# A change to a kernel

A Trainium2 kernel in Tile for eight cores. Each change is traced through the code before it is run; then its result is given, and at the end why.

## The inputs

From the reference program:

~~~python
kernel_name = 'mk_flamingo_gated_d1_seqx_r4_a2100c'
~~~

The reference program's inputs, by name, type and shape, before any split over the cores:

~~~text
x: bfloat16 [32, 128, 512]
ctx_512: bfloat16 [32, 128, 128]
g_xattn: bfloat16 [1]
g_ffn: bfloat16 [1]
L0_ffn_Wr: bfloat16 [512, 7]
L0_ffn_br: bfloat16 [7]
L0_ffn_gate_bias: bfloat16 [7]
L0_ffn_Wup: bfloat16 [7, 512, 512]
L0_ffn_bup: bfloat16 [7, 512]
L0_ffn_Wgate: bfloat16 [7, 512, 512]
L0_ffn_bgate: bfloat16 [7, 512]
L0_ffn_Wdown: bfloat16 [7, 512, 512]
L0_ffn_bdown: bfloat16 [7, 512]
L0_ffn_Wsu: bfloat16 [512, 512]
L0_ffn_bsu: bfloat16 [512]
L0_ffn_Wsg: bfloat16 [512, 512]
L0_ffn_bsg: bfloat16 [512]
L0_ffn_Wsd: bfloat16 [512, 512]
L0_ffn_bsd: bfloat16 [512]
~~~

## The kernel

This version passes the check below.

~~~python
from contextlib import ExitStack
import concourse.bass as bass
import concourse.tile as tile
from concourse import dve_ops, mybir
from concourse.libnrt import PhysicalAddress, logical_to_physical_core_id
from concourse.replica_groups import get_dma_mask_from_physical
F32 = mybir.dt.float32
BF16 = mybir.dt.bfloat16
I32 = mybir.dt.int32
U32 = mybir.dt.uint32
U16 = mybir.dt.uint16
ACTF = mybir.ActivationFunctionType
ALU = mybir.AluOpType
AX = mybir.AxisListType
NB = 4
E = 7
def input_shard_spec():
    ax = ("core_a", "core_b", "hbm")
    return {"x": (ax, None, None), "ctx_512": (ax, None, None)}
KLIM = 200.0
def rsqrt(nc, pool, var, n, tag, res):
    v = pool.tile([128, n], F32, name=f"rs_v{tag}")
    y = pool.tile([128, n], F32, name=f"rs_y{tag}")
    t = pool.tile([128, n], F32, name=f"rs_t{tag}")
    res.append(y)
    nc.vector.tensor_scalar(out=v[:], in0=var, scalar1=1e-5, scalar2=None, op0=ALU.add)
    yield
    nc.vector.tensor_scalar(
        out=y[:].bitcast(I32), in0=v[:].bitcast(I32), scalar1=1, scalar2=None, op0=ALU.logical_shift_right
    )
    yield
    nc.vector.tensor_scalar(
        out=y[:].bitcast(I32), in0=y[:].bitcast(I32), scalar1=-1.0, scalar2=float(0x5F3759DF), op0=ALU.mult, op1=ALU.add
    )
    for _ in range(2):
        yield
        nc.vector.tensor_tensor(out=t[:], in0=y[:], in1=y[:], op=ALU.mult)
        yield
        nc.vector.scalar_tensor_tensor(out=t[:], in0=t[:], scalar=-0.5, in1=v[:], op0=ALU.mult, op1=ALU.mult)
        yield
        nc.vector.scalar_tensor_tensor(out=y[:], in0=t[:], scalar=1.5, in1=y[:], op0=ALU.add, op1=ALU.mult)
    yield
def drain(*gens):
    gens = list(gens)
    while gens:
        for g in list(gens):
            if next(g, gens) is gens:
                gens.remove(g)
def kernel(tc: tile.TileContext, ins: dict, outs: list) -> None:
    nc = tc.nc
    x, ctx = ins["x"], ins["ctx_512"]
    out = outs[0]
    with ExitStack() as st:
        const = st.enter_context(tc.tile_pool(name="const", bufs=1))
        wpool = st.enter_context(tc.tile_pool(name="w", bufs=1))
        small = st.enter_context(tc.tile_pool(name="small", bufs=2))
        psp = st.enter_context(tc.tile_pool(name="psp", bufs=1, space=bass.MemoryType.PSUM))
        work = st.enter_context(tc.tile_pool(name="work", bufs=2))
        def pt(shape, dt, name):
            return psp.tile(shape, dt, name=name, tag="pt", bufs=2)
        def pbig(shape, name):
            return psp.tile(shape, F32, name=name, tag="big", bufs=2)
        def pacc(name):
            return psp.tile([128, 2, 512], F32, name=name, tag="acc", bufs=1)
        call = const.tile([128, NB, 128], BF16, name="call")
        nc.sync.dma_start(out=call[:], in_=ctx[:, :, :].rearrange("b t d -> t b d"))
        xs = []
        for b in range(NB):
            xt = const.tile([128, 512], BF16, name=f"x{b}")
            (nc.scalar if b % 2 == 0 else nc.sync).dma_start(out=xt[:], in_=x[b])
            xs.append(xt)
        gts = const.tile([128, 2], BF16, name="gts")
        rb = const.tile([128, 2, 8], BF16, name="rb")
        nc.gpsimd.memset(rb[:], -1.0e30)
        wr = const.tile([128, 4, 8], BF16, name="wr")
        bst = const.tile([64, 128], BF16, name="bst")
        bdn = const.tile([16, 512], BF16, name="bdn")
        nc.gpsimd.memset(wr[:], 0.0)
        nc.gpsimd.memset(bdn[:], 0.0)
        nc.sync.dma_start(out=gts[:, 0:1], in_=ins["g_xattn"][:].partition_broadcast(128))
        nc.sync.dma_start(out=gts[:, 1:2], in_=ins["g_ffn"][:].partition_broadcast(128))
        nc.sync.dma_start(out=wr[:, :, 0:E], in_=ins["L0_ffn_Wr"][:, :].rearrange("(k p) e -> p k e", p=128))
        nc.sync.dma_start(out=rb[:, 0, 0:E], in_=ins["L0_ffn_br"][:].partition_broadcast(128))
        nc.sync.dma_start(out=rb[:, 1, 0:E], in_=ins["L0_ffn_gate_bias"][:].partition_broadcast(128))
        W = {}
        def load_w(key, ap):
            t = wpool.tile([128, 4, 512], BF16, name=f"w_{key[0]}_{key[1]}")
            nc.sync.dma_start(out=t[:], in_=ap.rearrange("(k p) n -> p k n", p=128))
            W[key] = t
        load_w(("u", 7), ins["L0_ffn_Wsu"][:, :])
        load_w(("g", 7), ins["L0_ffn_Wsg"][:, :])
        load_w(("d", 7), ins["L0_ffn_Wsd"][:, :])
        for e in range(E):
            load_w(("u", e), ins["L0_ffn_Wup"][e])
            load_w(("g", e), ins["L0_ffn_Wgate"][e])
            load_w(("d", e), ins["L0_ffn_Wdown"][e])
        onesb = const.tile([128, 256], BF16, name="onesb")
        nc.vector.memset(onesb[:], 1.0)
        ident = const.tile([128, 128], BF16, name="ident")
        nc.gpsimd.affine_select(
            out=ident[:], in_=onesb[:, 0:128], pattern=[[-1, 128]], compare_op=ALU.is_equal, fill=0.0, base=0,
            channel_multiplier=1)
        xnp, cp, vvs = [], [], []
        for b in range(NB):
            t = const.tile([128, 8, 32], BF16, name=f"cp{b}")
            nc.gpsimd.memset(t[:], 1.0)
            nc.gpsimd.tensor_copy(t[:, :, 0:16], call[:, b, :].rearrange("p (k d) -> p k d", d=16))
            cp.append(t)
            t = const.tile([128, 2, 4, 4, 32], BF16, name=f"xnp{b}")
            (nc.vector if b < 2 else nc.gpsimd).memset(t[:], 0.0)
            xnp.append(t)
        tg = const.tile([128, 2], F32, name="tg")
        for b in range(NB):
            vvs.append(const.tile([128, 8, 17], BF16, name=f"vv{b}"))
            nc.gpsimd.memset(vvs[b][:], 1.0)
        def make_vv(b):
            nc.gpsimd.tensor_scalar(
                out=vvs[b][:, :, 0:16], in0=call[:, b, :].rearrange("p (k d) -> p k d", d=16), scalar1=tg[:, 0:1],
                scalar2=None, op0=ALU.mult)
        nc.scalar.dma_start(out=bst[0:28, :], in_=ins["L0_ffn_bup"][:, :].rearrange("e (k p) -> (e k) p", p=128))
        nc.scalar.dma_start(out=bst[28:32, :], in_=ins["L0_ffn_bsu"][:].rearrange("(k p) -> k p", p=128))
        nc.scalar.dma_start(out=bst[32:60, :], in_=ins["L0_ffn_bgate"][:, :].rearrange("e (k p) -> (e k) p", p=128))
        nc.scalar.dma_start(out=bst[60:64, :], in_=ins["L0_ffn_bsg"][:].rearrange("(k p) -> k p", p=128))
        nc.scalar.dma_start(out=bdn[0:7, :], in_=ins["L0_ffn_bdown"][:, :])
        nc.scalar.dma_start(out=bdn[7:8, :], in_=ins["L0_ffn_bsd"][:].rearrange("(o h) -> o h", o=1))
        ub = const.tile([128, 128], BF16, name="ub")
        bT = const.tile([128, 64], F32, name="bT")
        sel = const.tile([16, E, 128], BF16, name="sel")
        ggs = [const.tile([128, 4, 256], BF16, name=f"gg{i}") for i in range(3)]
        x1s = [const.tile([128, 2, 512], F32, name=f"x1_{g}") for g in range(2)]
        xns = [const.tile([128, 2, 512], BF16, name=f"xn_{g}") for g in range(2)]
        xTs = [const.tile([128, 4, 256], BF16, name=f"xT{g}") for g in range(2)]
        posm = [const.tile([128, 2, 8], F32, name=f"posm{g}") for g in range(2)]
        wpb = [const.tile([128, 2, 16], BF16, name=f"wpb{g}") for g in range(2)]
        wpT = [const.tile([16, 2, 128], BF16, name=f"wpT{g}") for g in range(2)]
        cnts = [const.tile([128, 8, 2], I32, name=f"cnt{g}") for g in range(2)]
        dummy = const.tile([128, 1], F32, name="dummy")
        iota8 = const.tile([128, 8], I32, name="iota8")
        iota256 = const.tile([128, 256], BF16, name="iota256")
        slot = const.tile([128, 2], F32, name="slot")
        def pool_constants():
            for t, pat, cm in ((iota8, [[1, 8]], 0), (iota256, [[1, 256]], 0), (slot, [[128, 2]], 1)):
                nc.gpsimd.iota(t[:], pattern=pat, base=0, channel_multiplier=cm, allow_small_or_imprecise_dtypes=True)
            nc.gpsimd.affine_select(
                out=ub[:], in_=onesb[:, 0:128], pattern=[[1, 128]], compare_op=ALU.is_gt, fill=0.0, base=0,
                channel_multiplier=-1)
            nc.gpsimd.affine_select(
                out=ub[:], in_=ub[:], pattern=[[1, 128]], compare_op=ALU.not_equal, fill=-1024.0, base=0,
                channel_multiplier=-1)
            for g in range(2):
                nc.gpsimd.memset(wpb[g][:, :, 7:8], 1.0)
            nc.gpsimd.memset(sel[:], 1.0)
            nc.gpsimd.affine_select(
                out=sel[:], in_=sel[:], pattern=[[-1, E], [0, 128]], compare_op=ALU.is_equal, fill=0.0, base=-8,
                channel_multiplier=1)
            for t in ggs:
                nc.gpsimd.memset(t[:], 0.0)
        mvs = {}
        rs = {}
        def bn(b, pool, tag=""):
            bs = small.tile([128, 6], F32, name="bs", bufs=4)
            nc.vector.bn_stats(bs[:], xs[b][:])
            return bs
        def aggr(b, bs, mv):
            nc.vector.bn_aggr(mv[:, b % mv.shape[1], :], bs[:])
        def ln1(b, dst, mv, r, ss=(0, 1)):
            k = b % mv.shape[1]
            for s in ss:
                nc.vector.tensor_scalar(
                    out=dst[:, s, :, :, 0:16].rearrange("p g k d -> p k g d"),
                    in0=xs[b][:, s * 256 : s * 256 + 256].rearrange("p (k g d) -> p k g d", g=4, d=16),
                    scalar1=mv[:, k, 0:1], scalar2=r[:, k : k + 1], op0=ALU.subtract, op1=ALU.mult,
                )
        kTs = [const.tile([128, 2, 128], BF16, name=f"kT{b}") for b in range(NB)]
        qTs = [const.tile([128, 2, 4, 128], BF16, name=f"qT{b}") for b in range(NB)]
        def k_pe(b):
            pk = pt([128, 2, 128], BF16, "pk")
            for s in range(2):
                nc.tensor.transpose(pk[:, s, :], cp[b][:, s * 4 : s * 4 + 4, :].rearrange("p k d -> p (k d)"), ident[:])
            return pk
        def q_pe(b, xq):
            pq = pt([128, 2, 4, 128], BF16, "pq")
            for s in range(2):
                for g in range(4):
                    nc.tensor.transpose(pq[:, s, g, :], xq[:, s, g].rearrange("p k d -> p (k d)"), ident[:])
            return pq
        def slow_maxima():
            xq = work.tile([128, 2, 4, 4, 32], BF16, name="xq", tag="P")
            nc.vector.memset(xq[:], 0.0)
            mv = small.tile([128, NB, 2], F32, name="mvs")
            for b in range(NB):
                aggr(b, bn(b, small), mv)
            r = []
            drain(rsqrt(nc, small, mv[:, :, 1], NB, "s", r))
            for b in range(NB):
                ln1(b, xq, mv, r[0])
                pk = k_pe(b)
                nc.vector.tensor_copy(kTs[b][:], pk[:])
                pq = q_pe(b, xq)
                nc.vector.tensor_copy(qTs[b][:], pq[:])
                for s in range(2):
                    mneg = small.tile([128, 4, 4], F32, name="mneg")
                    for j in range(4):
                        ps = pt([128, 4, 128], F32, "ps")
                        for g in range(4):
                            nc.tensor.matmul(
                                ps[:, g, :], lhsT=qTs[b][32 * j : 32 * j + 16, s, g, :],
                                rhs=kTs[b][32 * j : 32 * j + 16, s, :], start=True, stop=True)
                        nc.vector.tensor_reduce(out=mneg[:, :, j], in_=ps[:], axis=AX.X, op=ALU.max)
                    nc.vector.tensor_scalar(
                        out=xnp[b][:, s, :, :, 16], in0=mneg[:], scalar1=-1.0, scalar2=None, op0=ALU.mult)
        Ps = [None] * NB
        def score(b, q):
            s, jp = q // 2, q % 2
            if q == 0:
                Ps[b] = work.tile([128, 8, 512], BF16, name="P", tag="P")
            sc = pbig([128, 2, 512], "sc")
            for jj in range(2):
                j = jp * 2 + jj
                nc.tensor.matmul(
                    sc[:, jj, :], lhsT=kTs[b][32 * j : 32 * j + 17, s, :],
                    rhs=qTs[b][32 * j : 32 * j + 17, s].rearrange("p g t -> p (g t)"), start=True, stop=True,
                )
            k0 = s * 4 + jp * 2
            nc.scalar.activation(Ps[b][:, k0 : k0 + 2, :], sc[:], ACTF.Exp, scale=0.25)
        pos_ = {}
        def values(b):
            pa = pacc("po")
            pos_[b] = po = pa[:, :, 0:272].rearrange("p f (h d) -> p f h d", d=17)
            for k in range(8):
                for g in range(4):
                    nc.tensor.matmul(
                        po[:, k // 4, (k % 4) * 4 + g, :], lhsT=Ps[b][:, k, g * 128 : (g + 1) * 128],
                        rhs=vvs[b][:, k, :], start=True, stop=True,
                    )
        aos = {}
        def g_norm(b):
            po = pos_[b]
            rec = small.tile([128, 2, 16], F32, name="rec")
            nc.vector.reciprocal(rec[:], po[:, :, :, 16])
            yield
            aos[b] = ao = work.tile([128, 512], F32, name="ao")
            nc.vector.tensor_tensor(
                out=ao[:].rearrange("p (f h d) -> p f h d", f=2, d=16),
                in0=po[:, :, :, 0:16], in1=rec[:].unsqueeze(3).to_broadcast([128, 2, 16, 16]), op=ALU.mult,
            )
            yield
        def g_ln2(b, lag=0):
            g, t = b // 2, b % 2
            x1, xT, xn2 = x1s[g][:, t, :], xTs[g], xns[g][:, t, :]
            (nc.gpsimd if b > 1 else nc.vector).tensor_tensor(out=x1, in0=aos[b][:], in1=xs[b][:], op=ALU.add)
            for _ in range(1 + lag):
                yield
            mv2 = small.tile([128, 2], F32, name="mv2")
            bs2 = small.tile([128, 6], F32, name="bs2")
            nc.vector.bn_stats(bs2[:], x1)
            yield
            nc.vector.bn_aggr(mv2[:], bs2[:])
            yield
            r = []
            yield from rsqrt(nc, small, mv2[:, 1:2], 1, "b", r)
            nc.vector.tensor_scalar(
                out=xn2, in0=x1, scalar1=mv2[:, 0:1], scalar2=r[0][:], op0=ALU.subtract, op1=ALU.mult)
            for _ in range(1 + lag):
                yield
            px = pt([128, 4, 128], BF16, "px")
            for k in range(4):
                nc.tensor.transpose(px[:, k, :], xn2[:, k * 128 : (k + 1) * 128], ident[:])
            for _ in range(1 + lag):
                yield
            nc.vector.tensor_copy(xT[:, :, t * 128 : (t + 1) * 128], px[:])
            for _ in range(1 + lag):
                yield
        def g_router(g, lag=0):
            xT = xTs[g]
            pg = pt([128, 2, 8], F32, "pg")
            for t in range(2):
                for k in range(4):
                    nc.tensor.matmul(
                        pg[:, t, :], lhsT=xT[:, k, t * 128 : (t + 1) * 128], rhs=wr[:, k, :],
                        start=(k == 0), stop=(k == 3),
                    )
            for _ in range(1 + lag):
                yield
            gate = small.tile([128, 2, 8], F32, name="gate")
            bg = small.tile([128, 2, 8], F32, name="bg")
            nc.vector.tensor_tensor(
                out=gate[:], in0=pg[:], in1=rb[:, 0:1, :].to_broadcast([128, 2, 8]), op=ALU.add)
            yield
            nc.vector.tensor_tensor(
                out=bg[:], in0=gate[:], in1=rb[:, 1:2, :].to_broadcast([128, 2, 8]), op=ALU.add)
            yield
            mx = small.tile([128, 2, 8], F32, name="mx")
            mi = small.tile([128, 2, 8], U32, name="mi")
            for t in range(2):
                nc.vector.max(out=mx[:, t, :], in_=bg[:, t, :])
            yield
            for t in range(2):
                nc.vector.max_index(out=mi[:, t, :], in_max=mx[:, t, :], in_values=bg[:, t, :])
            yield
            oh = small.tile([128, 2, 2, 8], F32, name="oh")
            nc.vector.tensor_tensor(
                out=oh[:], in0=iota8[:].unsqueeze(1).unsqueeze(1).to_broadcast([128, 2, 2, 8]),
                in1=mi[:, :, 0:2].bitcast(I32).unsqueeze(3).to_broadcast([128, 2, 2, 8]), op=ALU.is_equal,
            )
            yield
            M = small.tile([128, 2, 8], BF16, name="M")
            nc.vector.tensor_tensor(out=M[:], in0=oh[:, :, 0, :], in1=oh[:, :, 1, :], op=ALU.add)
            Mh = small.tile([128, 2, 8], F32, name="Mh")
            yield
            nc.vector.tensor_scalar(out=Mh[:], in0=M[:], scalar1=0.5, scalar2=None, op0=ALU.mult)
            for _ in range(lag):
                yield
            pp = pt([128, 3, 8], F32, "pp")
            nc.tensor.matmul(pp[:, 0, :], lhsT=ub[:], rhs=M[:, 0, :], start=True, stop=True)
            nc.tensor.matmul(pp[:, 1, :], lhsT=ub[:], rhs=M[:, 1, :], start=True, stop=False)
            nc.tensor.matmul(pp[:, 1, :], lhsT=onesb[:, 0:128], rhs=M[:, 0, :], start=False, stop=True)
            nc.tensor.matmul(pp[:, 2, :], lhsT=onesb[:, 0:128], rhs=M[:, 0, :], start=True, stop=False)
            nc.tensor.matmul(pp[:, 2, :], lhsT=onesb[:, 0:128], rhs=M[:, 1, :], start=False, stop=True)
            yield
            mg = small.tile([128, 2, 8], F32, name="mg")
            nc.vector.tensor_tensor(out=mg[:], in0=Mh[:], in1=gate[:], op=ALU.mult)
            yield
            gs = small.tile([128, 2], F32, name="gs")
            nc.vector.tensor_reduce(out=gs[:], in_=mg[:], axis=AX.X, op=ALU.add)
            for _ in range(1 + lag):
                yield
            nc.vector.tensor_scalar(out=posm[g][:], in0=pp[:, 0:2, :], scalar1=1024.0, scalar2=None, op0=ALU.add)
            z = small.tile([128, 2, 8], F32, name="z")
            nc.vector.tensor_tensor(
                out=z[:], in0=gate[:], in1=gs[:].unsqueeze(2).to_broadcast([128, 2, 8]), op=ALU.subtract)
            for _ in range(lag):
                yield
            nc.scalar.activation(z[:], z[:], ACTF.Tanh)
            yield
            nc.vector.tensor_scalar(
                out=wpb[g][:, :, 8:16], in0=pp[:, 0:2, :], scalar1=1024.0, scalar2=None, op0=ALU.add)
            nc.vector.tensor_scalar(out=cnts[g][:, :, 0], in0=pp[:, 2, :], scalar1=1.0, scalar2=None, op0=ALU.max)
            bigc = small.tile([128, 8], F32, name="bigc")
            nc.vector.tensor_scalar(
                out=bigc[:], in0=pp[:, 2, :], scalar1=128.5, scalar2=511.0, op0=ALU.is_gt, op1=ALU.mult)
            for _ in range(1 + lag):
                yield
            nc.vector.tensor_scalar(out=cnts[g][:, :, 1], in0=bigc[:], scalar1=1.0, scalar2=None, op0=ALU.add)
            nc.vector.scalar_tensor_tensor(
                out=wpb[g][:, :, 0:7], in0=z[:, :, 0:7], scalar=1.0, in1=Mh[:, :, 0:7], op0=ALU.add, op1=ALU.mult)
            for _ in range(1 + lag):
                yield
            pw = pt([16, 2, 128], BF16, "pw")
            for t in range(2):
                nc.tensor.transpose(pw[:, t, :], wpb[g][:, t, :], ident[:])
            for _ in range(1 + lag):
                yield
            nc.vector.tensor_copy(wpT[g][:], pw[:])
            yield
        regs = {}
        def load_regs(i, g, e):
            why = "a count of 256 tokens, at least 1, and one of two constants"
            for eng, nm in ((nc.tensor, "pe"), (nc.scalar, "act"), (nc.vector, "dve")):
                _, (n, n2) = nc.values_load_multi_w_load_instructions(
                    cnts[g][0:1, e, :], engines=[eng.engine], min_val=1, max_val=512,
                    skip_runtime_bounds_check_because=why)
                r = [eng.shape_register((i % 8) * 4 + k) for k in range(3)]
                eng.move_shape(r, [[(1, n)], [(1, n2)], [(1, n), (256, 4)]])
                regs[nm, g, e], regs[nm + "2", g, e], regs[nm + "4", g, e] = r
        def dyn(ap, key, g, e):
            return ap if e == 7 else ap.shape_from_register(regs[key, g, e])
        state = {}
        background = []
        def bg(n=1):
            for _ in range(n):
                if background and next(background[0], background) is background:
                    background.pop(0)
        def stage_d(i, g, e):
            while g and background:
                bg()
            s = state[i] = {}
            if e == 7:
                s["x"] = xTs[g]
                return
            load_regs(i, g, e)
            S = work.tile([128, 2, 256], BF16, name="S", bufs=3)
            for t in range(2):
                nc.gpsimd.tensor_scalar(
                    out=S[:, t, :], in0=iota256[:], scalar1=posm[g][:, t, e : e + 1], scalar2=None, op0=ALU.is_equal)
            ps = pt([128, 512], F32, "pst")
            nc.tensor.matmul(
                ps[:, 0:256], lhsT=sel[:, e, :], rhs=wpT[g][:].rearrange("p t c -> p (t c)"), start=True, stop=True)
            for c in range(2):
                for t in range(2):
                    nc.tensor.matmul(
                        ps[:, 256 + c : 257 + c], lhsT=S[:, t, c * 128 : (c + 1) * 128], rhs=wpb[g][:, t, e : e + 1],
                        start=(t == 0), stop=(t == 1))
            ST = work.tile([128, 2, 256], BF16, name="ST", bufs=5)
            for c in range(2):
                nc.vector.tensor_scalar(
                    out=ST[:, c, :], in0=ps[:, 0:256], scalar1=slot[:, c : c + 1], scalar2=None, op0=ALU.is_equal)
                bg()
            pr = small.tile([128, 2], F32, name="pr", bufs=6)
            nc.vector.tensor_copy(pr[:], ps[:, 256:258])
            px = pbig([128, 4, 256], "pxg")
            for m in range(4):
                for t in range(2):
                    nc.tensor.matmul(
                        dyn(px[:, m, :], "pe", g, e), lhsT=xns[g][:, t, m * 128 : (m + 1) * 128],
                        rhs=dyn(S[:, t, :], "pe", g, e), start=(t == 0), stop=(t == 1))
            xg = work.tile([128, 4, 256], BF16, name="xg", bufs=3)
            nc.vector.tensor_copy(dyn(xg[:], "dve4", g, e), dyn(px[:], "dve4", g, e))
            bg()
            s["x"], s["ST"], s["pr"] = xg, ST, pr
        def ffn_up(i, g, e, kind, src):
            p = pbig([128, 4, 256], "p" + kind)
            for m in range(4):
                for k in range(4):
                    nc.tensor.matmul(
                        dyn(p[:, m, :], "pe", g, e), lhsT=W[kind, e][:, k, m * 128 : (m + 1) * 128],
                        rhs=dyn(src[:, k, :], "pe", g, e), start=(k == 0), stop=(k == 3))
            return p
        def stage_u(i, g, e):
            s = state[i]
            p = ffn_up(i, g, e, "u", s["x"])
            s["u"] = work.tile([128, 4, 256], BF16, name="u", bufs=3)
            for m in range(4):
                nc.vector.tensor_scalar(
                    out=dyn(s["u"][:, m, :], "dve", g, e), in0=dyn(p[:, m, :], "dve", g, e),
                    scalar1=bT[:, e * 4 + m : e * 4 + m + 1], scalar2=None, op0=ALU.add)
                bg()
        def stage_g(i, g, e):
            s = state[i]
            p = ffn_up(i, g, e, "g", s["u"])
            sg = work.tile([128, 4, 256], BF16, name="sg")
            for m in range(4):
                nc.scalar.activation(
                    dyn(sg[:, m, :], "act", g, e), dyn(p[:, m, :], "act", g, e), ACTF.Silu,
                    bias=bT[:, 32 + e * 4 + m : 33 + e * 4 + m])
            s["sg"] = sg
        def stage_m(i, g, e):
            s = state[i]
            sg = s["sg"]
            s["gg"] = gg = ggs[i % 3]
            for m in range(4):
                if e == 7:
                    nc.vector.tensor_tensor(out=gg[:, m, :], in0=sg[:, m, :], in1=s["u"][:, m, :], op=ALU.mult)
                else:
                    nc.vector.custom_op(
                        dve_ops.TENSOR_TENSOR_REDUCE, out=dyn(gg[:, m, :], "dve", g, e),
                        in0=dyn(sg[:, m, :], "dve", g, e), in1=dyn(s["u"][:, m, :], "dve", g, e), s0=0.0, s1=1.0)
                bg()
        def first(g):
            if g in accs:
                return False
            accs[g] = pacc(f"acc{g}")
            return True
        accs = {}
        def stage_dn(i, g, e):
            s = state[i]
            gg = s["gg"]
            if e == 7:
                st0 = first(g)
                for t in range(2):
                    for k in range(4):
                        nc.tensor.matmul(
                            accs[g][:, t, :], lhsT=gg[:, k, t * 128 : (t + 1) * 128], rhs=W["d", 7][:, k, :],
                            start=st0 and k == 0, stop=False)
                    nc.tensor.matmul(accs[g][:, t, :], lhsT=wpT[g][:, t, :], rhs=bdn[:], start=False, stop=False)
                return
            y = work.tile([128, 2, 512], BF16, name="y", bufs=3)
            for c in range(2):
                py = pt([128, 512], F32, "py")
                for k in range(4):
                    o, w = py[:], W["d", e][:, k, :]
                    if c:
                        o, w = o.shape_from_register(regs["pe2", g, e]), w.shape_from_register(regs["pe2", g, e])
                    nc.tensor.matmul(
                        o, lhsT=gg[:, k, c * 128 : (c + 1) * 128], rhs=w, start=(k == 0), stop=(k == 3))
                if c == 0:
                    nc.scalar.mul(y[:, 0, :], py[:], s["pr"][:, 0:1])
                else:
                    r = regs["act2", g, e]
                    nc.scalar.activation(
                        y[:, 1, :].shape_from_register(r), py[:].shape_from_register(r), ACTF.Identity, scale=s["pr"][:, 1:2])
            s["y"] = y
        def stage_c(i, g, e, last, cc):
            s = state[i]
            if e == 7:
                return
            st0 = first(g)
            for t in range(2):
                for c in range(2):
                    o, w = accs[g][:, t, :], s["y"][:, c, :]
                    if c:
                        o, w = o.shape_from_register(regs["pe2", g, e]), w.shape_from_register(regs["pe2", g, e])
                    nc.tensor.matmul(
                        o, lhsT=s["ST"][:, c, t * 128 : (t + 1) * 128], rhs=w, start=st0 and c == 0,
                        stop=last and c == 1)
                if last:
                    finish_tile(g, t, cc)
        every = nc.dram_tensor("every", [2, 2, 7, 128, 512], BF16)
        o4 = out[:, :, :].rearrange("(r g b) t h -> g b r t h", g=2, b=2)
        ET = mybir.EngineType
        def finish_tile(g, t, cc):
            res = work.tile([128, 512], BF16, name="res")
            nc.vector.scalar_tensor_tensor(
                out=res[:], in0=accs[g][:, t, :], scalar=tg[:, 1:2], in1=x1s[g][:, t, :], op0=ALU.mult, op1=ALU.add)
            ev = every[g, t]
            recv = cc.sems[2 * g + t]
            for arm in tc.SwitchCoreId([ET.Pool, ET.SP], n=256):
                rank = arm.logical % 8
                base = arm.logical - rank
                if rank:
                    phys = logical_to_physical_core_id(base, arm.node_id_4)
                    pa = PhysicalAddress.from_phys(phys, node_id=arm.node_id_4)
                    mask = get_dma_mask_from_physical(arm.pa.phys, phys)
                    cc.remote_dma(
                        ev[rank - 1], res[:], remote_sem=recv, pid=pa.pnc, routing_id=pa.rid, dma_engine_mask=mask)
                else:
                    if g == 0 and t == 0:
                        cc.wait_entry_barrier(synchronizes=[every[:, :, :, :, :]])
                    n = 0
                    for r in range(1, 8):
                        sp = logical_to_physical_core_id(base + r, arm.node_id_4)
                        n += bin(get_dma_mask_from_physical(sp, arm.pa.phys)).count("1")
                    nc.sync.dma_start(out=o4[g, t, 0], in_=res[:])
                    cc.wait_inc(recv, n, acquire=[ev])
                    nc.sync.dma_start(out=o4[g, t, 1:8], in_=ev)
        jobs = [(0, 7)] + [(0, e) for e in range(E)] + [(1, 0), (1, 7)] + [(1, e) for e in range(1, E)]
        N = len(jobs)
        def step(i):
            if i < N:
                stage_g(i, *jobs[i])
            if i - 1 < N:
                stage_dn(i - 1, *jobs[i - 1])
            if i < N:
                stage_m(i, *jobs[i])
            if i + 1 < N:
                stage_u(i + 1, *jobs[i + 1])
            j = i - 2
            if j >= 0:
                g, e = jobs[j]
                stage_c(j, g, e, j + 1 == N or jobs[j + 1][0] != g, cc)
            if i + 2 < N:
                stage_d(i + 2, *jobs[i + 2])
        def attention_phase():
            nc.scalar.activation(dummy[:], onesb[:, 0:1], ACTF.Exp)
            mvA = const.tile([128, 2, 2], F32, name="mvA")
            mvB = const.tile([128, 2, 2], F32, name="mvB")
            ksq = work.tile([128, NB * 128], F32, name="ksq", tag="P")
            nc.scalar.activation(ksq[:], call[:].rearrange("p b d -> p (b d)"), ACTF.Square)
            nc.scalar.activation(tg[:], gts[:], ACTF.Tanh)
            bs0 = bn(0, small)
            kn = const.tile([128, 32], F32, name="kn")
            nc.vector.tensor_reduce(out=kn[:], in_=ksq[:].rearrange("p (k d) -> p k d", d=16), axis=AX.X, op=ALU.add)
            aggr(0, bs0, mvA)
            kok = const.tile([128, 32], BF16, name="kok")
            nc.vector.tensor_scalar(out=kok[:], in0=kn[:], scalar1=KLIM, scalar2=None, op0=ALU.is_le)
            bs1 = bn(1, small)
            pf = pt([128, 32], F32, "pf")
            nc.tensor.matmul(pf[:], lhsT=onesb[:, 0:128], rhs=kok[:], start=True, stop=True)
            kmin = const.tile([128, 1], F32, name="kmin")
            nc.vector.tensor_reduce(out=kmin[:], in_=pf[:], axis=AX.X, op=ALU.min)
            aggr(1, bs1, mvA)
            kflag = const.tile([128, 1], I32, name="kflag")
            nc.vector.tensor_scalar(out=kflag[:], in0=kmin[:], scalar1=127.5, scalar2=None, op0=ALU.is_lt)
            flag = nc.values_load(
                kflag[0:1, 0:1], engines=[ET.PE, ET.DVE], min_val=0, max_val=1,
                skip_runtime_bounds_check_because="a comparison writes 0 or 1")
            with tc.If(flag > 0):
                slow_maxima()
            for b in range(NB):
                make_vv(b)
            pool_constants()
            rA, rB = [], []
            pk0, pk1 = k_pe(0), k_pe(1)
            def g_kT():
                nc.vector.tensor_copy(kTs[0][:], pk0[:])
                yield
                yield
                nc.vector.tensor_copy(kTs[1][:], pk1[:])
            drain(rsqrt(nc, const, mvA[:, :, 1], 2, "A", rA), g_kT())
            ln1(0, xnp[0], mvA, rA[0])
            pq0 = q_pe(0, xnp[0])
            ln1(1, xnp[1], mvA, rA[0])
            nc.vector.tensor_copy(qTs[0][:, 0], pq0[:, 0])
            score(0, 0)
            score(0, 1)
            nc.vector.tensor_copy(qTs[0][:, 1], pq0[:, 1])
            pq1 = q_pe(1, xnp[1])
            bs2 = bn(2, small)
            score(0, 2)
            score(0, 3)
            nc.vector.tensor_copy(qTs[1][:], pq1[:])
            bs3 = bn(3, small)
            aggr(2, bs2, mvB)
            aggr(3, bs3, mvB)
            pk2, pk3 = k_pe(2), k_pe(3)
            def g_kT2():
                yield
                nc.vector.tensor_copy(kTs[2][:], pk2[:])
                yield
                yield
                nc.vector.tensor_copy(kTs[3][:], pk3[:])
            score(1, 0)
            drain(rsqrt(nc, const, mvB[:, :, 1], 2, "B", rB), g_kT2())
            ln1(2, xnp[2], mvB, rB[0])
            pq2 = q_pe(2, xnp[2])
            ln1(3, xnp[3], mvB, rB[0])
            nc.vector.tensor_copy(qTs[2][:], pq2[:])
            score(1, 1)
            values(0)
            pq3 = q_pe(3, xnp[3])
            nc.vector.tensor_copy(qTs[3][:], pq3[:])
            drain(g_norm(0))
            score(1, 2)
            score(1, 3)
            pb = pt([128, 64], BF16, "pb")
            nc.tensor.transpose(pb[:], bst[:], ident[0:64, 0:64])
            l0 = g_ln2(0)
            for _ in range(4):
                next(l0)
            nc.vector.tensor_copy(bT[:], pb[:])
            score(2, 0)
            score(2, 1)
            values(1)
            def b1():
                yield from g_norm(1)
                yield from g_ln2(1)
            drain(b1(), l0)
            score(2, 2)
            score(2, 3)
            score(3, 0)
            score(3, 1)
        with tc.collective(
            replica_groups=[list(range(8))], shared_outs=[every[:, :, :, :, :]], sems=4
        ) as cc:
            with tc.manual_schedule(engines={ET.PE, ET.Activation, ET.DVE}):
                attention_phase()
                values(2)
                r0 = g_router(0)
                next(r0)
                score(3, 2)
                score(3, 3)
                nc.scalar.activation(dummy[:], onesb[:, 0:1], ACTF.Silu)
                def tail_b():
                    gens = [g_ln2(2, 3), g_ln2(3, 3)]
                    while gens:
                        for x in list(gens):
                            if next(x, gens) is gens:
                                gens.remove(x)
                        yield
                    yield from g_router(1, 3)
                drain(g_norm(2))
                values(3)
                stage_d(0, *jobs[0])
                drain(r0)
                drain(g_norm(3))
                background.append(tail_b())
                stage_u(0, *jobs[0])
                stage_g(0, *jobs[0])
                stage_d(1, *jobs[1])
                stage_m(0, *jobs[0])
                stage_u(1, *jobs[1])
                stage_d(2, *jobs[2])
                for i in range(1, N + 2):
                    step(i)
~~~

## The check

Each version is built for the chip and then run in the instruction-level simulator with its race detector on. The run must end, and the outputs must be finite and agree with the reference within bounds. A version can fail by a data race, a semaphore race, a deadlock, NaN or inf, wrong values, a read of memory that it has not written, or a refusal by the build. The simulator fills memory that was never written with NaN and refuses most reads of bytes that still belong to an earlier tile. Tile gives a tile its slot at its first write; tiles of one tag take their slots in the order in which the code first writes them, while other ready work may be reordered; a deadlock over slots is found when the kernel is built.

## Change 1, to the kernel above

~~~diff
--- before.py
+++ after.py
@@ -117,12 +117,6 @@
             nc.gpsimd.tensor_scalar(
                 out=vvs[b][:, :, 0:16], in0=call[:, b, :].rearrange("p (k d) -> p k d", d=16), scalar1=tg[:, 0:1],
                 scalar2=None, op0=ALU.mult)
-        nc.scalar.dma_start(out=bst[0:28, :], in_=ins["L0_ffn_bup"][:, :].rearrange("e (k p) -> (e k) p", p=128))
-        nc.scalar.dma_start(out=bst[28:32, :], in_=ins["L0_ffn_bsu"][:].rearrange("(k p) -> k p", p=128))
-        nc.scalar.dma_start(out=bst[32:60, :], in_=ins["L0_ffn_bgate"][:, :].rearrange("e (k p) -> (e k) p", p=128))
-        nc.scalar.dma_start(out=bst[60:64, :], in_=ins["L0_ffn_bsg"][:].rearrange("(k p) -> k p", p=128))
-        nc.scalar.dma_start(out=bdn[0:7, :], in_=ins["L0_ffn_bdown"][:, :])
-        nc.scalar.dma_start(out=bdn[7:8, :], in_=ins["L0_ffn_bsd"][:].rearrange("(o h) -> o h", o=1))
         ub = const.tile([128, 128], BF16, name="ub")
         bT = const.tile([128, 64], F32, name="bT")
         sel = const.tile([16, E, 128], BF16, name="sel")
@@ -139,6 +133,12 @@
         iota256 = const.tile([128, 256], BF16, name="iota256")
         slot = const.tile([128, 2], F32, name="slot")
         def pool_constants():
+            nc.gpsimd.dma_start(out=bst[0:28, :], in_=ins["L0_ffn_bup"][:, :].rearrange("e (k p) -> (e k) p", p=128))
+            nc.gpsimd.dma_start(out=bst[28:32, :], in_=ins["L0_ffn_bsu"][:].rearrange("(k p) -> k p", p=128))
+            nc.gpsimd.dma_start(out=bst[32:60, :], in_=ins["L0_ffn_bgate"][:, :].rearrange("e (k p) -> (e k) p", p=128))
+            nc.gpsimd.dma_start(out=bst[60:64, :], in_=ins["L0_ffn_bsg"][:].rearrange("(k p) -> k p", p=128))
+            nc.gpsimd.dma_start(out=bdn[0:7, :], in_=ins["L0_ffn_bdown"][:, :])
+            nc.gpsimd.dma_start(out=bdn[7:8, :], in_=ins["L0_ffn_bsd"][:].rearrange("(o h) -> o h", o=1))
             for t, pat, cm in ((iota8, [[1, 8]], 0), (iota256, [[1, 256]], 0), (slot, [[128, 2]], 1)):
                 nc.gpsimd.iota(t[:], pattern=pat, base=0, channel_multiplier=cm, allow_small_or_imprecise_dtypes=True)
             nc.gpsimd.affine_select(
@@ -408,26 +408,28 @@
             nc.vector.tensor_copy(dyn(xg[:], "dve4", g, e), dyn(px[:], "dve4", g, e))
             bg()
             s["x"], s["ST"], s["pr"] = xg, ST, pr
-        def ffn_up(i, g, e, kind, src):
-            p = pbig([128, 4, 256], "p" + kind)
-            for m in range(4):
+        def ffn_up(p, g, e, kind, src, ms=range(4)):
+            for m in ms:
                 for k in range(4):
                     nc.tensor.matmul(
                         dyn(p[:, m, :], "pe", g, e), lhsT=W[kind, e][:, k, m * 128 : (m + 1) * 128],
                         rhs=dyn(src[:, k, :], "pe", g, e), start=(k == 0), stop=(k == 3))
-            return p
+        def u_out(i, g, e, p, ms=range(4)):
+            for m in ms:
+                nc.vector.tensor_scalar(
+                    out=dyn(state[i]["u"][:, m, :], "dve", g, e), in0=dyn(p[:, m, :], "dve", g, e),
+                    scalar1=bT[:, e * 4 + m : e * 4 + m + 1], scalar2=None, op0=ALU.add)
+                bg()
         def stage_u(i, g, e):
             s = state[i]
-            p = ffn_up(i, g, e, "u", s["x"])
+            p = pbig([128, 4, 256], "pu")
             s["u"] = work.tile([128, 4, 256], BF16, name="u", bufs=3)
-            for m in range(4):
-                nc.vector.tensor_scalar(
-                    out=dyn(s["u"][:, m, :], "dve", g, e), in0=dyn(p[:, m, :], "dve", g, e),
-                    scalar1=bT[:, e * 4 + m : e * 4 + m + 1], scalar2=None, op0=ALU.add)
-                bg()
+            ffn_up(p, g, e, "u", s["x"])
+            u_out(i, g, e, p)
         def stage_g(i, g, e):
             s = state[i]
-            p = ffn_up(i, g, e, "g", s["u"])
+            p = pbig([128, 4, 256], "pg")
+            ffn_up(p, g, e, "g", s["u"])
             sg = work.tile([128, 4, 256], BF16, name="sg")
             for m in range(4):
                 nc.scalar.activation(
@@ -600,46 +602,54 @@
                 yield
                 nc.vector.tensor_copy(kTs[3][:], pk3[:])
             score(1, 0)
+            score(1, 1)
             drain(rsqrt(nc, const, mvB[:, :, 1], 2, "B", rB), g_kT2())
             ln1(2, xnp[2], mvB, rB[0])
+            ln1(3, xnp[3], mvB, rB[0])
+            values(0)
+            drain(g_norm(0))
+            score(1, 2)
             pq2 = q_pe(2, xnp[2])
-            ln1(3, xnp[3], mvB, rB[0])
             nc.vector.tensor_copy(qTs[2][:], pq2[:])
-            score(1, 1)
-            values(0)
+            score(1, 3)
             pq3 = q_pe(3, xnp[3])
             nc.vector.tensor_copy(qTs[3][:], pq3[:])
-            drain(g_norm(0))
-            score(1, 2)
-            score(1, 3)
-            pb = pt([128, 64], BF16, "pb")
-            nc.tensor.transpose(pb[:], bst[:], ident[0:64, 0:64])
+            score(2, 0)
             l0 = g_ln2(0)
             for _ in range(4):
                 next(l0)
-            nc.vector.tensor_copy(bT[:], pb[:])
-            score(2, 0)
             score(2, 1)
             values(1)
+            score(2, 2)
+            score(2, 3)
             def b1():
                 yield from g_norm(1)
                 yield from g_ln2(1)
-            drain(b1(), l0)
-            score(2, 2)
-            score(2, 3)
+            b1_ = b1()
+            for _ in range(4):
+                next(l0)
+                next(b1_)
             score(3, 0)
+            for _ in range(6):
+                next(l0)
+                next(b1_)
             score(3, 1)
+            values(2)
+            for _ in range(4):
+                next(b1_)
+            score(3, 2)
+            drain(l0, b1_)
         with tc.collective(
             replica_groups=[list(range(8))], shared_outs=[every[:, :, :, :, :]], sems=4
         ) as cc:
             with tc.manual_schedule(engines={ET.PE, ET.Activation, ET.DVE}):
                 attention_phase()
-                values(2)
                 r0 = g_router(0)
                 next(r0)
-                score(3, 2)
                 score(3, 3)
                 nc.scalar.activation(dummy[:], onesb[:, 0:1], ACTF.Silu)
+                pb = pt([128, 64], BF16, "pb")
+                nc.tensor.transpose(pb[:], bst[:], ident[0:64, 0:64])
                 def tail_b():
                     gens = [g_ln2(2, 3), g_ln2(3, 3)]
                     while gens:
@@ -648,17 +658,36 @@
                                 gens.remove(x)
                         yield
                     yield from g_router(1, 3)
+                for _ in range(6):
+                    next(r0)
+                j0 = jobs[0]
+                stage_d(0, *j0)
+                p0 = pbig([128, 4, 256], "pu")
+                state[0]["u"] = work.tile([128, 4, 256], BF16, name="u", bufs=3)
+                ffn_up(p0, *j0, "u", xTs[0], (0, 1))
+                next(r0)
+                nc.vector.tensor_copy(bT[:], pb[:])
+                next(r0)
                 drain(g_norm(2))
+                u_out(0, *j0, p0, (0,))
+                next(r0)
+                u_out(0, *j0, p0, (1,))
+                ffn_up(p0, *j0, "u", xTs[0], (2,))
+                next(r0)
+                next(r0)
+                u_out(0, *j0, p0, (2,))
+                ffn_up(p0, *j0, "u", xTs[0], (3,))
+                next(r0)
                 values(3)
-                stage_d(0, *jobs[0])
+                next(r0)
+                u_out(0, *j0, p0, (3,))
                 drain(r0)
                 drain(g_norm(3))
                 background.append(tail_b())
-                stage_u(0, *jobs[0])
-                stage_g(0, *jobs[0])
                 stage_d(1, *jobs[1])
-                stage_m(0, *jobs[0])
+                stage_g(0, *j0)
                 stage_u(1, *jobs[1])
+                stage_m(0, *j0)
                 stage_d(2, *jobs[2])
                 for i in range(1, N + 2):
                     step(i)
~~~

### Trace

1. The hunks, in order.
 - Six bias loads into `bst` and `bdn` move from `nc.scalar` to `nc.gpsimd`, inside `pool_constants()`.
 - `ffn_up` takes `p` and `ms`. `u_out` is new and carries the bias add plus `bg()`. `stage_u` and `stage_g` allocate their own tag `big` tiles.
 - The attention tail is reordered: scores, `values(0..2)`, `q_pe(2)`, `q_pe(3)`, and the generators `l0` and `b1_`. These touch tags `pt`, `big`, `acc` and `P`.
 - In the collective block, `pb`/`bT` move after `score(3, 3)`, and job 0's up projection is interleaved with `r0`.
 - The start order becomes `stage_d(1)`, `stage_g(0)`, `stage_u(1)`, `stage_m(0)`, `stage_d(2)`. `stage_u(0)` now runs before `background.append(tail_b())`.

2. Bias loads. Are the bytes written before they are read? `pool_constants()` is called early in `attention_phase()`. `bst` is first read by `nc.tensor.transpose(pb[:], bst[:], ...)` after `score(3, 3)`, and `bdn` in `stage_dn` at e = 7. `memset(bdn)` is traced earlier. The dependencies are recorded on the tiles, so the new queue changes no order. Rows 0-27, 28-31, 32-59 and 60-63 still fill all of `bst`.

3. Tag `P`, two slots. `ksq` comes first, `xq` only in the branch, then P0 to P3. P2 is first written by `score(2, 0)`. `values(0)`, the last reader of P0, stands before it. P3 is first written by `score(3, 0)`, and `values(1)` precedes that. `values(3)` follows `score(3, 3)`. This closes.

4. Tag `acc`, one slot. `values(1)` follows `drain(g_norm(0))`. `values(2)` needs po1 read: four `next(b1_)` emit the reciprocal, the product, the x1 add and bn_stats, all earlier. `values(3)` follows `drain(g_norm(2))`. acc0 follows `drain(g_norm(3))`.

5. Tag `pt`, two slots, through the prelude. The order is pk2, pk3, pq2, pq3, px0, px1, pg, pb, pp, pw.
 - pq2 reuses pk2, copied in the `g_kT2` drain. pq3 reuses pk3, also copied there.
 - px0 and px1 follow the qTs[2] and qTs[3] copies. pg follows `drain(l0, b1_)`.
 - `r0` with lag 0: call 1 is pg, 2 gate, 3 bg, 4 max, 5 max_index, 6 oh, 7 M. The first call and the six in the loop end there.
 - Call 8 writes pp into pg's slot, and gate was already read. Then `bT` copies pb. Calls 9 to 13 are mg, gs, posm/tanh, wpb/cnts, wpb 0:7. Call 14 is pw in pb's slot, after that copy. The drain finishes wpT.
 Every release stands before the write that needs it.

6. Job 0's up projection. p0 is [128, 4, 256] fp32, or 4096 bytes: m = 0, 1 in one bank and m = 2, 3 in the next. The m = 3 matmuls write the bank that `u_out(..., (2,))` reads. Could that collide? It is one tile with traced accesses, so the same-bank pair is ordered. The m = 2 group is complete when m = 3 issues its `start`, so clearing bits loses no sum; the Trainium skill's PSUM page says `first_mm` clears bits and not data. `bT` is written before `u_out(..., (0,))`. `state[0]` is created by `stage_d(0, *j0)`.

7. Does moving `stage_u(0)` before `background.append` matter? Its four `bg()` calls now meet an empty list, so `tail_b` starts four calls later relative to the job stages. Its steps, both generators advancing together with lag 3:
 - Step 1 x1 add, yields 1-4; step 5 bn_stats; step 6 bn_aggr.
 - rsqrt takes steps 7-15: add, shift, magic, then tt, stt, stt, tt, stt, stt.
 - Step 16 xn2, yields 16-19.
 - Step 20 `px = pt(...)` and transposes, in both generators, so two `pt` tiles at once; yields 20-23.
 - Step 24 both `tensor_copy(xT...)` read px. Step 29 is the router's pg.

8. The `bg()` calls after the append. `stage_d` at e < 7 makes three: two in the ST loop and one after xg. `stage_m` and `u_out` make four each.
 - `stage_d(1)`: 1-3. `stage_u(1)`: 4-7. `stage_m(0)`: 8-11. `stage_d(2)`: 12-14.
 - `step(1)`: `stage_g(1)` none; `stage_dn(0)` is e = 7, with none and no `pt`; `stage_m(1)`: 15-18; `stage_u(2)`: 19-22; `stage_c` skipped as j = -1; `stage_d(3)`: 23-25.
 So both px tiles are written at step 20, within `stage_u(2)` after m = 1. Their copies come at step 24, the second `bg()` of `stage_d(3)`'s ST loop. jobs[3] is (0, 2), so `while g and background` does not run.

9. `stage_d(3)` with those slots. Before it, both `pt` slots hold px of b = 2 and px of b = 3, neither copied.
 - PE: `ps = pt([128, 512], F32, "pst")` is first written by the `sel` matmul. It needs the first px's slot, which is free only after that px's `tensor_copy`.
 - DVE, in program order: ST c = 0 reads `ps[:, 0:256]`; bg 23 emits nothing; ST c = 1 reads ps; bg 24 emits the px copies.
 - `tc.manual_schedule(engines={ET.PE, ET.Activation, ET.DVE})` keeps DVE in that order, so the px copy cannot pass ST c = 0.
 Hence the pst matmul waits for the px copy, the copy stands behind ST c = 0, and ST c = 0 waits for the pst matmul. This is a cycle.

10. Could the old order meet the same thing? There, `stage_u(0)` used 1-4, `stage_d(1)` 5-7, `stage_m(0)` 8-11, `stage_u(1)` 12-15, `stage_d(2)` 16-18, `stage_m(1)` 19-22, `stage_u(2)` 23-26. px was written at 20 and copied at 24, both before `stage_d(3)`'s pst. The shift of four is what carries the copy past pst's first write.

11. Is there another way out? A third `pt` slot does not exist (`bufs=2`), and the two px tiles are the latest in the tag, so no older tile can be freed. The earlier pst tiles of `stage_d(1)` and `stage_d(2)` end with their `pr` copies, before step 20. The cycle involves no timing; it is fixed by program order.

12. Weighing. Steps 2 to 6 close. Steps 8 and 9 give a certain cycle between PE and DVE over tag `pt`, present on every schedule since both engines are held to the written order. The forecast is that the build finds a slot deadlock at `stage_d(3)`, before any value could be compared.

Verdict before the run: it deadlocks (chance of passing: 4 in 100).

### Result

The version deadlocked.

~~~text
concourse.bass_interp.DeadlockException: Deadlock detected!
Tile S_1764 (needed by I-1765, InstTensorScalarPtr from kernel.py::384) is waiting for a slot of tag 'S' (without tag= or offset=, a tile's tag is its name) of pool 'work' (bufs=3); all of that tag's slots are held by S_1345, S_1481, S_1630.
Tile pst_1348 (needed by I-1349, InstMatmult from kernel.py::387) is waiting for a slot of tag 'pt' of pool 'psp' (bufs=2); all of that tag's slots are held by px_1297, px_1302.
If the tiles on a line above must be live at the same time, raise bufs= for their tag or give some of them another tag.
Core 0, ins I-1350, InstMatmult from kernel.py::391 deadlocked waiting for instruction I-1349, InstMatmult from kernel.py::387 to start in instruction I-1350
Core 0, ins I-1351, InstMatmult from kernel.py::391 deadlocked waiting for instruction I-1349, InstMatmult from kernel.py::387 to start in instruction I-1351
Core 0, ins I-1351, InstMatmult from kernel.py::391 deadlocked waiting for instruction I-1350, InstMatmult from kernel.py::391 to start in instruction I-1351
Core 0, ins I-1352, InstMatmult from kernel.py::391 deadlocked waiting for instruction I-1351, InstMatmult from kernel.py::391 to start in instruction I-1352
Core 0, ins I-1355, InstTensorScalarPtr from kernel.py::396 deadlocked waiting for instruction I-1349, InstMatmult from kernel.py::387 to complete in instruction I-1355
Core 0, ins I-1355, InstTensorScalarPtr from kernel.py::396 deadlocked waiting for instruction I-1351, InstMatmult fr
~~~

## Trying a fix

Steps 8 and 9 found this: `px_1297` and `px_1302` are the two px tiles, `pst_1348` is the pst tile of `stage_d(3)`, and I-1355 is its first `ST` write. The repair can supply the four `bg()` calls that the early up projection no longer gives `tail_b`.

~~~diff
--- before.py
+++ after.py
@@ -685,4 +685,5 @@
                 drain(g_norm(3))
                 background.append(tail_b())
+                bg(4)
                 stage_d(1, *jobs[1])
                 stage_g(0, *j0)
~~~

The four calls emit only the two x1 adds on Pool. `stage_d(1)` then takes 5-7, `stage_u(1)` 8-11, `stage_m(0)` 12-15, `stage_d(2)` 16-18, `stage_m(1)` 19-22 and `stage_u(2)` 23-26. Both px copies come at 24, before the pst of `stage_d(3)`, and the router keeps the passing kernel's places. `ao` has two slots for its two live tiles. What remains is a fault in the reordered prelude that the deadlock hid; its slot counts close. Chance of passing: 90 in 100.

The patched version passed the check.

The run confirms that the four calls remove the deadlock and that no second fault lay behind it; the patched version was not run on a chip. The patch cures the fault, keeps all hunks of the change, and gives up only that `tail_b` starts four calls later. The margin still rests on a count. The code also shows room for `bg(4)` between `stage_d(1)` and `stage_g(0)`, which no run tested.

## Why change 1 failed

The deciding rule is that a tile's first write waits for a free slot of its tag, while PE and DVE keep the written order under `tc.manual_schedule`. The slot count is in the code, and the message shows the wait. Before the change, the `bg()` calls of `stage_u(0)` came after `background.append(tail_b())`, so both `px` copies preceded that `pst`. Nothing but this count protected the lines.

On a chip. The build stops while the instructions are being ordered, so no program exists and nothing reaches a chip.

The trace in hindsight. Steps 8 and 9 decided it, and they hold: the recount puts the first write of both `px` tiles and their copies on either side of that `pst`. Step 10 holds too and pointed at the repair, since the patched version gives back the shift of four and passes. Step 9 took from `manual_schedule` that DVE keeps the written order, and both runs agree with it.

To carry over. When a change moves work across the start of a generator that is stepped by call counts, recount which stage each tile's first write and last read fall in. Where the tiles in between hold every slot of the tag, check that no in-order engine must use a later tile of that tag before it reaches the read that frees a slot.
